# A change to a kernel

A Trainium2 kernel in raw Bass. Each change is traced through the code before it is run; then its result is given, and at the end why.

## The inputs

The reference program's inputs, by name, type and shape:

~~~text
x: float32 [2, 1024, 256]
cond_1024: float32 [2, 256]
L0_cond_w_q: float32 [256, 256]
L0_cond_b_q: float32 [256]
L0_cond_w_k: float32 [256, 256]
L0_cond_b_k: float32 [256]
L0_cond_w_v: float32 [256, 256]
L0_cond_b_v: float32 [256]
L0_cond_w_o: float32 [256, 256]
L0_cond_b_o: float32 [256]
L0_cond_w_f1: float32 [256, 1024]
L0_cond_b_f1: float32 [1024]
L0_cond_w_f2: float32 [1024, 256]
L0_cond_b_f2: float32 [256]
L0_cond_w_ada: float32 [256, 1536]
L0_cond_b_ada: float32 [1536]
~~~

## The kernel

This version passes the check below. Parts that the changes do not touch are left out, as marked.

~~~python
import math
from contextlib import ExitStack
import numpy as np
import concourse.bass as bass
from concourse import mybir
F32 = mybir.dt.float32
F16 = mybir.dt.float16
I32 = mybir.dt.int32
ALU = mybir.AluOpType
ACT = mybir.ActivationFunctionType
AX_X = mybir.AxisListType.X
P = 128
B, S, D, H, FF = 2, 1024, 256, 16, 1024
HD = D // H
KD = D // P
KF = FF // P
TILES = B * S // P
TB = TILES // B
CH = 2
HG = 4
RING = 3
QW = 512
GROUPS = B * (S // QW) * (H // HG)
KT = S // P
KTU = 2
UNITS = GROUPS * KT * KTU
UT = QW // P
LAYER_UNITS = TILES // UT
EPS = 1e-7
EPS2 = EPS * EPS
MAX_TANH = float(np.float32(1.0 - 1e-5))
A = math.atanh(MAX_TANH)
def _beta(a, b):
    return math.exp(math.lgamma(a) + math.lgamma(b) - math.lgamma(a + b))
C = _beta(HD / 2, 0.5) / _beta(D / 2, 0.5)
assert C * C > H and A * A / math.sqrt(HD) < 60
SH1, SC1, G1, SH2, SC2, G2 = range(6)
def _atanh_series():
    w = (0.5 - 0.5 * np.cos(np.pi * (np.arange(2000) + 0.5) / 2000)) / 9
    fit = np.polynomial.chebyshev.Chebyshev.fit(w, np.arctanh(np.sqrt(w)) / np.sqrt(w), 4)
    return [float(c) for c in fit.convert(kind=np.polynomial.Polynomial).coef]
ATANH = _atanh_series()
def group(g):
    n = H // HG
    return g // (2 * n), g // n % 2, g % n
def timeline():
    fill = {}
    def put(unit, *jobs):
        for job in jobs:
            fill.setdefault(int(unit), []).append(job)
    out = [("ada", i) for i in range(6)] + [("u_all", 0)]
    chunks = TB // CH
    out += [("uT", 0), ("za", 0), ("zv", 0), ("zb", 0)]
    fold = [[("foldT", i) for i in range(4)] + [("foldF", 0)], [("foldF", 1)], [("foldB", 0)], []]
    for c in range(chunks):
        out += [("split", c), ("parts", c)]
        out += fold[c]
        if c + 1 < chunks:
            out += [("uT", c + 1), ("za", c + 1), ("zv", c + 1), ("zb", c + 1)]
        out += [("qkT", 2 * c), ("qkT", 2 * c + 1)]
    out += [("stage", 0), ("sums_zero", 0)]
    put(1, ("x_stats", 1))
    put(5, ("x_norm", 1))
    for c, n in zip(range(chunks, 2 * chunks), PROJ_AT):
        for kind, later in PROJ_STEPS:
            put(n + later, (kind, c))
        put(n + QKT_STEPS[0], ("qkT", 2 * c))
        put(n + QKT_STEPS[1], ("qkT", 2 * c + 1))
    def layers(v, n, d):
        for kind, later in LAYER_STEPS:
            m = {"oT": 2, "y": 2, "u2T": 2, "ff": UT}.get(kind, 1)
            for i in range(m):
                put(n + (later + i * (2 if kind == "ff" else 1)) * d, (kind, m * v + i))
    for v, n in enumerate(LAYERS_AT):
        layers(v, n, LAYERS_PACE)
    layers(LAYER_UNITS - 1, UNITS + 8, 1)
    per = KT * KTU
    for n in range(UNITS):
        out.append(("exp", n))
        if n % KTU == KTU - 1 and n >= 2 * KTU - 1:
            out.append(("sums", n // KTU - 1))
        g = n // per
        if n % per == 3 and g:
            out.append(("acc", g - 1))
        if n % per == 2 and g + 1 < GROUPS:
            out.append(("stage", g + 1))
        if n % per == 6 and g:
            out.append(("accT", g - 1))
        out += fill.pop(n, [])
    out += [("sums", UNITS // KTU - 1), ("acc", GROUPS - 1), ("accT", GROUPS - 1)]
    for n in sorted(fill):
        out += fill[n]
    return out
PROJ_AT = (12, 38, 62, 86)
PROJ_STEPS = (("u", 0), ("u_sq", 2), ("uT", 4), ("za", 6), ("zv", 8), ("zb", 9), ("split", 11), ("parts", 14))
QKT_STEPS = (20, 22)
LAYER_STEPS = (("oT", 0), ("y", 2), ("gy", 4), ("mid", 7), ("mid_tanh", 9), ("x1", 10), ("x1_norm", 14),
               ("x1_rstd", 18), ("u2", 21), ("u2_norm", 24), ("u2T", 24), ("ff", 26), ("end", 33), ("end_y", 36),
               ("end_norm", 39), ("end_tanh", 42))
LAYERS_AT = (74, 138, 202)
LAYERS_PACE = 1.2
TIMELINE = timeline()
SCORES, SUMS = 2, 6
def bank_of(kind, n):
    early = n < TB // CH if kind in ("zb",) else n < TB
    return {
        "ada": lambda: SCORES + n, "uT": lambda: 0, "za": lambda: 1, "zv": lambda: 0,
        "zb": lambda: SUMS + 1 if early else 1, "foldT": lambda: SUMS, "foldF": lambda: SUMS,
        "foldB": lambda: SUMS, "qT": lambda: SCORES + 2 * (n % 2) if early else 0,
        "kT": lambda: SCORES + 1 + 2 * (n % 2) if early else 1, "accT": lambda: n % 2,
        "oT": lambda: n % 2, "y": lambda: n % 2, "u2T": lambda: n % 2, "ff": lambda: n % 2,
    }[kind]()
def uses_of_banks():
    at, count = {}, [0] * 8
    for kind, n in TIMELINE:
        keys = {"qkT": ("kT", "qT")}.get(kind, (kind,))
        if kind in ("ada", "uT", "za", "zv", "zb", "foldT", "foldF", "foldB", "qkT", "accT", "oT", "y", "u2T", "ff"):
            for key in keys:
                bank = bank_of(key, n)
                at[key, n] = (bank, count[bank])
                count[bank] += 1
    return at, count
BANK_USE, BANK_USES = uses_of_banks()
def build(nc, x, cond_t, w_ada, b_ada, w_qkv, b_qkv, w_o, b_o, w_f1, b_f1, b_f1_cols, w_f2, b_f2, out):
    with ExitStack() as ctx:
        def sb(name, shape, dt=F32):
            return ctx.enter_context(nc.sbuf_tensor(name, shape, dt))
        def sem(name):
            return ctx.enter_context(nc.semaphore(name))
        x_sb = sb("x_sb", [P, TILES, D])
        qT = sb("qT", [P, B, H // 2, S], F16)
        kT = sb("kT", [P, B, H // 2, S], F16)
        kz = sb("kz", [P, 2, HG, S], F16)
        v1 = sb("v1", [P, TILES, H, HD + 1])
        probs = sb("probs", [P, RING, HG, QW])
        attn0 = sb("attn0", [P, TB, D])
        accT = sb("accT", [P, QW])
# ... lines 138 to 151 left out
        uT = proj[:, 512:1024].rearrange("p (t k m) -> p t k m", t=CH, k=KD)
# ... lines 153 to 164 left out
        ada_sb = qT[:, 1].rearrange("p h s -> p (h s)").bitcast(F32)[:, 0:3072].rearrange("p (k n) -> p k n", k=KD)
# ... lines 166 to 172 left out
        def u_of(c):
            return u_batch[:, CH * c:CH * (c + 1)] if CH * c < TB else u_two
        at = [0]
        def cols(n):
            at[0] += n
            return small[:, at[0] - n:at[0]]
        stats = cols(2 * TILES).rearrange("p (t s) -> p t s", s=2)
        x_n2, x_rstd, b1_n2 = cols(TILES), cols(TILES), cols(1)
        cols(1)
        cond_sb = cols(KD * B).rearrange("p (k b) -> p k b", k=KD)
# ... lines 183 to 194 left out
        wk_ps = ctx.enter_context(nc.psum_tensor("wk_ps", [P, 2, 512], F32))
        sc_ps = ctx.enter_context(nc.psum_tensor("sc_ps", [P, 2, 2, QW], F32))
        acc_ps = ctx.enter_context(nc.psum_tensor("acc_ps", [P, 2, QW], F32))
        banks = [wk_ps[:, 0], wk_ps[:, 1], sc_ps[:, 0, 0], sc_ps[:, 0, 1], sc_ps[:, 1, 0], sc_ps[:, 1, 1],
                 acc_ps[:, 0], acc_ps[:, 1]]
        ld_x = [sem(f"ld_x{i}") for i in range(4)]
        ld_cond, ld_ada, ld_bada = sem("ld_cond"), sem("ld_ada"), sem("ld_bada")
        ld_qkv, ld_bqkv, ld_o, ld_bo = sem("ld_qkv"), sem("ld_bqkv"), sem("ld_o"), sem("ld_bo")
        ld_f1, ld_f2, ld_b1, ld_b1c, ld_b2 = sem("ld_f1"), sem("ld_f2"), sem("ld_b1"), sem("ld_b1c"), sem("ld_b2")
        consts = sem("consts")
        bank_full = [sem(f"bank{i}_full") for i in range(8)]
        bank_free = [sem(f"bank{i}_free") for i in range(8)]
        u_ready = sem("u_ready")
        usq_ready = sem("usq_ready")
        zsq_ready = sem("zsq_ready")
        parts_ready = sem("parts_ready")
        kz_ready = [sem(f"kz{i}_ready") for i in range(2)]
        sums_zeroed = sem("sums_zeroed")
        scores_ready = sem("scores_ready")
        probs_ready = sem("probs_ready")
        sums_done = sem("sums_done")
        acc_ready = sem("acc_ready")
        gy_ready = sem("gy_ready")
        ysq_ready = sem("ysq_ready")
        u2_ready, u2sq_ready = sem("u2_ready"), sem("u2sq_ready")
        norm_ready, tanh_ready = sem("norm_ready"), sem("tanh_ready")
        out_ready, stored = sem("out_ready"), sem("stored")
        b1sq_ready = sem("b1sq_ready")
        dve_chain, pool_chain, act_chain = sem("dve_chain"), sem("pool_chain"), sem("act_chain")
        block = ctx.enter_context(nc.Block())
        def full(eng, key, n):
            bank, use = BANK_USE[key, n]
            eng.wait_ge(bank_full[bank], use + 1)
            return banks[bank], bank_free[bank]
        def drained(eng, key, n):
            bank, use = BANK_USE[key, n]
            eng.wait_ge(bank_free[bank], use + 1)
        @block.sync
        def _(sp):
            sp.dma_start(cond_sb, cond_t).then_inc(ld_cond, 16)
            for i in range(2):
                sp.dma_start(x_sb[:, 4 * i:4 * i + 4], x[:, 4 * i:4 * i + 4]).then_inc(ld_x[i], 16)
            sp.dma_start(ada_sb, w_ada).then_inc(ld_ada, 16)
            sp.dma_start(wqkv_sb[:], w_qkv).then_inc(ld_qkv, 16)
            sp.dma_start(w1_sb, w_f1).then_inc(ld_f1, 16)
            sp.dma_start(w2w1[:, :, 0:D], w_f2).then_inc(ld_f2, 16)
            for i in range(2, 4):
                sp.dma_start(x_sb[:, 4 * i:4 * i + 4], x[:, 4 * i:4 * i + 4]).then_inc(ld_x[i], 16)
            sp.dma_start(wo_sb[:], w_o).then_inc(ld_o, 16)
            for kind, n in TIMELINE:
                if kind == "stage":
                    b, _, hg = group(n)
                    if n == 0:
                        sp.wait_ge(consts, 4)
                    if n >= 2:
                        sp.wait_ge(scores_ready, KTU * KT * (n - 1))
                    for t in range(TB * b, TB * (b + 1)):
                        drained(sp, "kT", t)
                    for odd in range(2):
                        rows = slice(64 * odd, 64 * odd + 64)
                        sp.dma_start(kz[rows, n % 2, odd::2], kT[rows, b, 2 * hg:2 * hg + 2]).then_inc(kz_ready[n % 2], 16)
                elif kind == "end_tanh":
                    sp.wait_ge(out_ready, n + 1)
                    sp.dma_start(out[:, UT * n:UT * (n + 1)], u2).then_inc(stored, 16)
            sp.wait_ge(stored, 16 * LAYER_UNITS)
        @block.gpsimd
        def _(pool):
            n = 0
            for t in (identf, ident):
                pool.memset(t[:], 0.0).then_inc(pool_chain, 1)
                n += 1
                pool.wait_ge(pool_chain, n)
                pool.affine_select(out=t[:], in_=t[:], compare_op=ALU.not_equal, fill=1.0, base=0,
                                   pattern=[[-1, P]], channel_multiplier=1).then_inc(consts, 1)
            pool.memset(v1[:, :, :, HD:HD + 1], 1.0).then_inc(consts, 1)
            pool.memset(kz[:].bitcast(F32), 0.0).then_inc(consts, 1)
        @block.scalar
        def _(act):
            act.dma_start(bada_sb, b_ada.partition_broadcast(P)).then_inc(ld_bada, 16)
            act.dma_start(bqkv_sb[:], b_qkv.partition_broadcast(P)).then_inc(ld_bqkv, 16)
            act.dma_start(b1c_sb, b_f1_cols).then_inc(ld_b1c, 16)
# ... lines 276 to 278 left out
            def square(a, junk, total):
                return act.activation(junk, a, ACT.Square, accum_out=total)
            def copy(o, key, n):
                bank, freed = full(act, key, n)
                if o.dtype == F16:
                    bank = bank.bitcast(F16)
                if len(o.shape) == 3:
                    bank = bank.rearrange("p (h m) -> p h m", m=o.shape[2])
                act.activation(o, bank, ACT.Copy).then_inc(freed, 1)
            chain = 0
            tanhs = 0
            for kind, n in TIMELINE:
# ... lines 291 to 315 left out
                elif kind == "exp":
                    kt = n // KTU
                    act.wait_ge(scores_ready, n + 1)
                    if n % KTU == 0 and kt >= RING:
                        act.wait_ge(sums_done, kt - RING + 1)
                    act.activation(probs[:, kt % RING, 2 * (n % 2):2 * (n % 2) + 2], sc_ps[:, n % 2],
                                   ACT.Exp, scale=1.0 / math.sqrt(HD)).then_inc(probs_ready, 1)
                elif kind == "mid":
                    act.wait_ge(gy_ready, 2 * n + 1)
# ... lines 325 to 351 left out
        def _(pe):
            def take(key, n):
                bank, use = BANK_USE[key, n]
                if use:
                    pe.wait_ge(bank_free[bank], use)
                return banks[bank], bank_full[bank]
            def product(o, lhs, rhs):
                for k in range(KD):
                    mm = pe.matmul(o, lhs(k), rhs(k), start=(k == 0), stop=(k == KD - 1))
                return mm
            def turn(bank, tiles):
                i = 0
                for tile in tiles:
                    for k in range(KD):
                        mm = pe.transpose(bank[:, P * i:P * (i + 1)], tile[:, P * k:P * (k + 1)], identf[:])
                        i += 1
                return mm
            for kind, n in TIMELINE:
                if kind == "ada":
                    if n == 0:
                        pe.wait_ge(ld_cond, 16)
                        pe.wait_ge(ld_ada, 16)
                    bank, filled = take(kind, n)
                    product(bank, lambda k: cond_sb[:, k, n // 3:n // 3 + 1].to_broadcast([P, P]),
                            lambda k: ada_sb[:, k, 512 * (n % 3):512 * (n % 3 + 1)]).then_inc(filled, 1)
                elif kind == "foldT":
                    if n == 0:
                        pe.wait_ge(ld_f1, 16)
# ... lines 380 to 384 left out
                    mm.then_inc(filled, 1)
                elif kind in ("foldF", "foldB"):
                    bank, filled = take(kind, n)
                    if n == 0:
                        pe.wait_ge(ld_f2, 16)
                        pe.wait_ge(ld_b1c, 16)
                    for f in range(KF):
                        lhs = (w2w1[:, f, D + P * n:D + P * (n + 1)] if kind == "foldF"
                               else b1c_sb[:, f:f + 1].to_broadcast([P, P]))
                        mm = pe.matmul(bank, lhs, w2w1[:, f], start=(f == 0), stop=(f == KF - 1))
                    mm.then_inc(filled, 1)
                elif kind == "uT":
                    bank, filled = take(kind, n)
                    pe.wait_ge(u_ready, CH * (n + 1))
                    if n == 0:
                        pe.wait_ge(consts, 4)
                    turn(bank, [u_of(n)[:, t] for t in range(CH)]).then_inc(filled, 1)
                elif kind == "za":
                    if n == 0:
                        pe.wait_ge(ld_qkv, 16)
                    drained(pe, "uT", n)
                    bank, filled = take("za", n)
                    product(bank, lambda k: uT[:, 0, k], lambda k: wqkv_sb[:, k, 0:2 * D]).then_inc(filled, 1)
                elif kind == "zv":
                    bank, filled = take("zv", n)
                    for t in range(CH):
                        mm = product(bank[:, D * t:D * (t + 1)], lambda k: uT[:, t, k],
                                     lambda k: wqkv_sb[:, k, 2 * D:3 * D])
                    mm.then_inc(filled, 1)
                elif kind == "zb":
                    bank, filled = take("zb", n)
                    product(bank, lambda k: uT[:, 1, k], lambda k: wqkv_sb[:, k, 0:2 * D]).then_inc(filled, 1)
                elif kind == "qkT":
                    pe.wait_ge(parts_ready, n // CH + 1)
                    for parts, key in ((k_parts, "kT"), (q_parts, "qT")):
                        bank, filled = take(key, n)
                        for h in range(H // 2):
                            h0 = H * (n % CH) + 2 * h
                            mm = pe.transpose(bank.bitcast(F16)[:, P * h:P * (h + 1)],
                                              parts[:, h0:h0 + 2].rearrange("p h s e -> p (h s e)"), ident[:])
                        mm.then_inc(filled, 1)
                elif kind == "exp":
                    g, kt = n // (KT * KTU), n // KTU % KT
                    b, qh, hg = group(g)
                    if n == 0:
                        for i in range(SCORES, SUMS):
                            pe.wait_ge(bank_free[i], BANK_USES[i])
                    if n % (KT * KTU) == 0:
                        pe.wait_ge(kz_ready[g % 2], 32 * (g // 2 + 1))
                    if n >= 2:
                        pe.wait_ge(probs_ready, n - 1)
                    for j in range(2):
                        mm = pe.matmul(sc_ps[:, n % 2, j], kz[:, g % 2, 2 * (n % 2) + j, P * kt:P * (kt + 1)],
                                       qT[:, b, 2 * hg + n % 2, QW * qh:QW * (qh + 1)], start=True, stop=True)
                    mm.then_inc(scores_ready, 1)
                elif kind == "sums":
                    g, kt = n // KT, n % KT
                    b, _, hg = group(g)
                    pe.wait_ge(probs_ready, KTU * (n + 1))
                    if n == 0:
                        pe.wait_ge(sums_zeroed, 1)
                    if kt == 0 and g >= 2:
                        pe.wait_ge(acc_ready, g - 1)
                    for j in range(HG):
                        mm = pe.matmul(acc_ps[32 * j:32 * j + HD + 1, g % 2], v1[:, TB * b + kt, HG * hg + j],
                                       probs[:, n % RING, j], start=(kt == 0), stop=(kt == KT - 1),
                                       tile_position=(0, 32 * j))
                    mm.then_inc(sums_done, 1)
                elif kind == "accT":
                    bank, filled = take(kind, n)
                    pe.wait_ge(acc_ready, n + 1)
                    for t in range(UT):
                        mm = pe.transpose(bank[:, P * t:P * (t + 1)], accT[:, P * t:P * (t + 1)], identf[:])
                    mm.then_inc(filled, 1)
                elif kind == "oT":
                    drained(pe, "accT", (H // HG) * (n // 2 + 1) - 1)
                    bank, filled = take(kind, n)
                    turn(bank, [attn[2 * n // TB][:, (2 * n + t) % TB] for t in range(2)]).then_inc(filled, 1)
                elif kind == "y":
                    if n == 0:
                        pe.wait_ge(ld_o, 16)
                    drained(pe, "oT", n)
                    bank, filled = take(kind, n)
                    for t in range(2):
                        mm = product(bank[:, D * t:D * (t + 1)], lambda k: tT[:, 2 * (n % 2) + t, k],
                                     lambda k: wo_sb[:, k])
                    mm.then_inc(filled, 1)
                elif kind == "u2T":
# ... lines 473 to 475 left out
                elif kind == "ff":
# ... lines 477 to 479 left out
                    bank, filled = take(kind, n)
                    product(bank, lambda k: tT[:, n % UT, k], lambda k: fg[:, k]).then_inc(filled, 1)
        @block.vector
        def _(dve):
            count = [0]
            def mark(ins):
                count[0] += 1
                ins.then_inc(dve_chain, 1)
                return count[0]
            def after(n):
                dve.wait_ge(dve_chain, n)
            def link(ins):
                after(mark(ins))
            def tt(o, a, b, op):
                return dve.tensor_tensor(o, a, b, op)
            def ts(o, a, s1, op1, s2=None, op2=None):
                if op2 is None:
                    return dve.tensor_scalar(o, a, s1, None, op1)
                return dve.tensor_scalar(o, a, s1, s2, op1, op2)
            def stt(o, a, s, b, op1, op2):
                return dve.scalar_tensor_tensor(o, a, s, b, op1, op2)
            dumps = [0, 0]
            def dot(a, b, o):
                if dumps[-2]:
                    after(dumps[-2])
                ins = dve.tensor_tensor_reduce(dump[:, len(dumps) % 2], a, b, 1.0, 0.0, ALU.mult, ALU.add, o)
                dumps.append(mark(ins))
                return dumps[-1]
            def rsqrt(y, a, t):
                link(ts(y.bitcast(I32), a.bitcast(I32), -0.5, ALU.mult, float(0x5F3759DF), ALU.add))
                for _ in range(3):
                    link(tt(t, y, y, ALU.mult))
                    link(stt(t, t, -0.5, a, ALU.mult, ALU.mult))
                    link(stt(y, t, 1.5, y, ALU.add, ALU.mult))
# ... lines 514 to 535 left out
            def row_norm(st, n2, w):
                t1, t2, n, s = (t[:, 0:w] for t in rowt[0:4])
                mean, var = st[:, :, 0], st[:, :, 1]
                link(tt(t1, mean, mean, ALU.mult))
                link(tt(t1, t1, var, ALU.add))
                mark(ts(n2, t1, float(D), ALU.mult))
                link(ts(t1, t1, float(D), ALU.mult, EPS2, ALU.max))
                rsqrt(t2, t1, n)
                link(tt(n, t1, t2, ALU.mult))
                link(ts(n, n, MAX_TANH, ALU.min))
                atanh(s, n, w)
            def row_rstd(st, rstd, w):
                t1, t2, n, s = (t[:, 0:w] for t in rowt[0:4])
                link(tt(s, s, t2, ALU.mult))
                link(tt(t1, s, s, ALU.mult))
                link(tt(t1, t1, st[:, :, 1], ALU.mult))
                link(ts(t1, t1, 1e-6, ALU.add))
                rsqrt(t2, t1, n)
                link(tt(rstd, s, t2, ALU.mult))
            def row_stats(st, rows, w):
                last = [mark(dve.bn_stats(bn[:, t], rows[:, t])) for t in range(w)]
                for t in range(w):
                    after(last[t])
                    last[t] = mark(dve.bn_aggr(st[:, t], bn[:, t]))
                after(last[-1])
            def clip(r, n2, t):
                link(ts(n2, n2, EPS2, ALU.max))
                rsqrt(r, n2, t)
                link(ts(r, r, A, ALU.mult, 1.0, ALU.min))
            def modulate(o, rows, st, rstd, scale, shift, w, u_sem, each):
                first = []
                for t in range(w + 1):
                    if t < w:
                        first.append(mark(stt(o(t), rows(t), st(t), scale, ALU.subtract, ALU.mult)))
                    if t:
                        after(first[t - 1])
                        row = stt(o(t - 1), o(t - 1), rstd(t - 1), shift, ALU.mult, ALU.add)
                        if each or t == w:
                            row.then_inc(u_sem, 1)
                        else:
                            mark(row)
            def mobius_norm():
                link(ts(s12, s12, EPS2, ALU.max))
                rsqrt(rs12, s12, ts12)
                mark(ts(r_, r_, A, ALU.mult, 1.0, ALU.min))
                link(tt(n_, s2, r_s2, ALU.mult))
                link(tt(n_, n_, r_, ALU.mult))
                ts(tanh_in, n_, EPS, ALU.max).then_inc(norm_ready, 1)
            def mobius_factors(x2, tanhs):
# ... lines 585 to 601 left out
                link(tt(b_, b_, t_, ALU.mult))
            dve.wait_ge(ld_bada, 16)
            for part in (SC1, SC2):
                mark(ts(bada_sb[:, D * part:D * (part + 1)], bada_sb[:, D * part:D * (part + 1)], 1.0, ALU.add))
            for i in range(2):
                dve.wait_ge(ld_x[i], 16)
            row_stats(stats[:, 0:TB], x_sb[:, 0:TB], TB)
            row_norm(stats[:, 0:TB], x_n2[:, 0:TB], TB)
            row_rstd(stats[:, 0:TB], x_rstd[:, 0:TB], TB)
            tanhs = 0
            for kind, n in TIMELINE:
                if kind == "ada":
                    bank, freed = full(dve, kind, n)
                    tt(mods[:, n // 3, 2 * (n % 3):2 * (n % 3) + 2].rearrange("p m d -> p (m d)"), bank,
                       bada_sb[:, 512 * (n % 3):512 * (n % 3 + 1)], ALU.add).then_inc(freed, 1)
                elif kind == "x_stats":
                    for i in range(2 * n, 2 * n + 2):
                        dve.wait_ge(ld_x[i], 16)
                    row_stats(stats[:, TB * n:TB * (n + 1)], x_sb[:, TB * n:TB * (n + 1)], TB)
                elif kind == "x_norm":
                    row_norm(stats[:, TB * n:TB * (n + 1)], x_n2[:, TB * n:TB * (n + 1)], TB)
                    row_rstd(stats[:, TB * n:TB * (n + 1)], x_rstd[:, TB * n:TB * (n + 1)], TB)
                elif kind in ("u_all", "u"):
                    w, dst = (TB, u_batch) if kind == "u_all" else (CH, u_two)
                    t0 = 0 if kind == "u_all" else CH * n
                    b = t0 // TB
                    if kind == "u_all":
                        for i in range(6):
                            drained(dve, "ada", i)
                    modulate(lambda t: dst[:, t], lambda t: x_sb[:, t0 + t], lambda t: stats[:, t0 + t, 0:1],
                             lambda t: x_rstd[:, t0 + t:t0 + t + 1], mods[:, b, SC1], mods[:, b, SH1], w,
                             u_ready, True)
                    if kind == "u_all":
                        dve.wait_ge(usq_ready, TB)
                        clip(ru, usq, clip_t)
                elif kind == "u_sq":
                    dve.wait_ge(usq_ready, CH * (n + 1))
                    clip(ru[:, 0:CH], usq[:, 0:CH], clip_t[:, 0:CH])
                elif kind == "uT" and CH * n >= TB:
                    bank, freed = full(dve, kind, n)
                    dve.tensor_copy(uT.rearrange("p t k m -> p (t k m)"), bank).then_inc(freed, 1)
                elif kind in ("za", "zv", "zb"):
                    if n == 0:
                        dve.wait_ge(ld_bqkv, 16)
                    t0 = CH * n if CH * n < TB else 0
                    bank, freed = full(dve, kind, n)
                    if kind == "za":
                        if n:
                            after(values)
                        stt(z[:, 0, 0:2 * D], bank, ru[:, t0:t0 + 1], bqkv_sb[:, 0:2 * D],
                            ALU.mult, ALU.add).then_inc(freed, 1)
                    elif kind == "zv":
                        mark(stt(z[:, 0, 2 * D:], bank[:, 0:D], ru[:, t0:t0 + 1], bqkv_sb[:, 2 * D:],
                                 ALU.mult, ALU.add))
                        stt(z[:, 1, 2 * D:], bank[:, D:2 * D], ru[:, t0 + 1:t0 + 2], bqkv_sb[:, 2 * D:],
                            ALU.mult, ALU.add).then_inc(freed, 1)
                    else:
                        stt(z[:, 1, 0:2 * D], bank, ru[:, t0 + 1:t0 + 2], bqkv_sb[:, 0:2 * D],
                            ALU.mult, ALU.add).then_inc(freed, 1)
                elif kind == "split":
                    if n:
                        after(values)
                    nh = CH * 3 * H
                    for t in range(CH):
                        dve.wait_ge(zsq_ready, CH * n + t + 1)
                        link(dve.tensor_reduce(ss[:, 3 * H * t:3 * H * (t + 1)],
                                               sq[:, t].rearrange("p (h e) -> p h e", e=HD), AX_X, ALU.add))
                    link(dve.tensor_reduce(ss[:, nh:], ss[:, 0:nh].rearrange("p (s h) -> p s h", h=H), AX_X, ALU.add))
                    link(ts(ss, ss, EPS2, ALU.max))
                    rsqrt(rn, ss, split_t)
                    link(ts(rn[:, nh:], rn[:, nh:], C * A, ALU.mult, C, ALU.min))
                    link(stt(ss[:, 0:nh].rearrange("p (s h) -> p s h", h=H),
                             rn[:, 0:nh].rearrange("p (s h) -> p s h", h=H), A,
                             rn[:, nh:].unsqueeze(2).to_broadcast([P, CH * 3, H]), ALU.mult, ALU.min))
                elif kind == "parts":
                    f = ss[:, 0:CH * 3 * H].rearrange("p (t h) -> p t h", t=CH)
                    qk = [mark(tt(z[:, t, 0:2 * D].rearrange("p (h e) -> p h e", e=HD),
                                  z[:, t, 0:2 * D].rearrange("p (h e) -> p h e", e=HD),
                                  f[:, t, 0:2 * H].unsqueeze(2).to_broadcast([P, 2 * H, HD]), ALU.mult))
                          for t in range(CH)]
                    his = []
                    for t in range(CH):
                        after(qk[t])
                        for s, parts in ((0, q_parts), (1, k_parts)):
                            his.append(mark(dve.tensor_copy(
                                parts[:, H * t:H * (t + 1), 0],
                                z[:, t, D * s:D * (s + 1)].rearrange("p (h e) -> p h e", e=HD))))
                    los = []
                    for t in range(CH):
                        for s, parts, lo in ((0, q_parts, 2), (1, k_parts, 1)):
                            after(his[2 * t + s])
                            los.append(mark(tt(parts[:, H * t:H * (t + 1), lo],
                                               z[:, t, D * s:D * (s + 1)].rearrange("p (h e) -> p h e", e=HD),
                                               parts[:, H * t:H * (t + 1), 0], ALU.subtract)))
                    mark(dve.tensor_copy(q_parts[:, :, 1], q_parts[:, :, 0]))
                    after(los[-1])
                    mark(dve.tensor_copy(q_parts[:, :, 3], q_parts[:, :, 2]))
                    dve.tensor_copy(k_parts[:, :, 2:4], k_parts[:, :, 0:2]).then_inc(parts_ready, 1)
                    for t in range(CH):
                        values = mark(tt(v1[:, CH * n + t, :, 0:HD], z[:, t, 2 * D:3 * D].rearrange("p (h e) -> p h e", e=HD),
                                f[:, t, 2 * H:3 * H].unsqueeze(2).to_broadcast([P, H, HD]), ALU.mult))
                elif kind == "qkT" and n >= TB:
                    for key, dst in (("kT", kT), ("qT", qT)):
                        bank, freed = full(dve, key, n)
                        dve.tensor_copy(dst[:, 1, :, P * (n - TB):P * (n - TB + 1)],
                                        bank.bitcast(F16).rearrange("p (h m) -> p h m", m=P)).then_inc(freed, 1)
                elif kind == "sums_zero":
                    for i in range(SUMS, 8):
                        dve.wait_ge(bank_free[i], BANK_USES[i])
                    dve.memset(acc_ps[:], 0.0).then_inc(sums_zeroed, 1)
                elif kind == "acc":
                    dve.wait_ge(sums_done, KT * (n + 1))
                    if n:
                        full(dve, "accT", n - 1)
                    dve.tensor_copy(accT[:], acc_ps[:, n % 2]).then_inc(acc_ready, 1)
                elif kind == "accT":
                    b, qh, hg = group(n)
                    bank, freed = full(dve, kind, n)
                    rows = bank.rearrange("p (t h e) -> p t h e", h=HG, e=32)
                    link(dve.reciprocal(rden, rows[:, :, :, HD]))
                    o = attn[b][:, UT * qh:UT * (qh + 1), HG * HD * hg:HG * HD * (hg + 1)]
                    tt(o.rearrange("p t (h e) -> p t h e", e=HD), rows[:, :, :, 0:HD],
                       rden.unsqueeze(3).to_broadcast([P, UT, HG, HD]), ALU.mult).then_inc(freed, 1)
                elif kind in ("oT", "u2T"):
                    bank, freed = full(dve, kind, n)
                    dve.tensor_copy(tT[:, 2 * (n % 2):2 * (n % 2) + 2].rearrange("p t k m -> p (t k m)"), bank
                                    ).then_inc(freed, 1)
                elif kind == "y":
                    if n == 0:
                        dve.wait_ge(ld_bo, 16)
                    bank, freed = full(dve, kind, n)
                    mark(stt(y_sb[:, 2 * (n % 2)], bank[:, 0:D], 1.0 / C, bo_sb[:], ALU.mult, ALU.add))
                    stt(y_sb[:, 2 * (n % 2) + 1], bank[:, D:], 1.0 / C, bo_sb[:], ALU.mult, ALU.add).then_inc(freed, 1)
                elif kind == "gy":
                    drained(dve, "y", 2 * n + 1)
                    b = UT * n // TB
                    tt(x1, y_sb, mods[:, b, G1].unsqueeze(1).to_broadcast([P, UT, D]), ALU.mult).then_inc(gy_ready, 1)
                    dve.wait_ge(gy_ready, 2 * n + 1)
                    for t in range(UT):
# ... lines 741 to 772 left out
                elif kind == "ff":
# ... lines 774 to 777 left out
                    dve.tensor_tensor_reduce(dump[:, 0], u2[:, t], bank[:, D:2 * D], 1.0, 0.0, ALU.mult, ALU.add,
                                             d1[:, t:t + 1]).then_inc(freed, 1)
                    drained(dve, kind, n)
                elif kind == "end":
# ... lines 782 to 791 left out
                elif kind == "end_y":
# ... lines 793 to 799 left out
                    after(rows[-1])
                    tt(gz, y_sb, mods[:, b, G2].unsqueeze(1).to_broadcast([P, UT, D]), ALU.mult).then_inc(gy_ready, 1)
                    dve.wait_ge(gy_ready, 2 * n + 2)
                    for t in range(UT):
# ... lines 804 to 819 left out
def kernel(x, cond_1024, L0_cond_w_q, L0_cond_b_q, L0_cond_w_k, L0_cond_b_k, L0_cond_w_v, L0_cond_b_v,
# ... lines 821 to 823 left out
    from concourse.bass_utils import run_bass_kernel_spmd
    def rows(w):
        w = np.asarray(w)
        return np.ascontiguousarray(w.reshape(-1, P, w.shape[-1]).transpose(1, 0, 2))
# ... lines 828 to 841 left out
    ap = {k: nc.dram_tensor(k, a.shape, mybir.dt.from_np(a.dtype), kind="ExternalInput").ap()
          for k, a in arrays.items()}
    out = nc.dram_tensor("out_x", (P, TILES, D), F32, kind="ExternalOutput").ap()
# ... lines 845 to 850 left out
~~~

## The check

Each version is built for the chip and then run in the instruction-level simulator with its race detector on. The run must end, and the outputs must be finite and agree with the reference within bounds. A version can fail by a data race, a semaphore race, a deadlock, NaN or inf, wrong values, a read of memory that it has not written, or a refusal by the build. The simulator fills memory that was never written with NaN and refuses most reads of bytes that still belong to an earlier tile.

## Change 1, to the kernel above

~~~diff
--- before.py
+++ after.py
@@ -43,25 +43,41 @@
 def group(g):
     n = H // HG
     return g // (2 * n), g // n % 2, g % n
+def key_tile_order():
+    first = [(g, kt) for part in (range(0, 4), range(4, 6), range(6, KT)) for g in range(2) for kt in part]
+    return first + [(g, kt) for g in range(2, GROUPS) for kt in range(KT)]
+ORDER = key_tile_order()
+LAST = [ORDER.index((g, KT - 1)) for g in range(GROUPS)]
+STAGES = [(g, *part) for part in ((0, 4), (4, 6), (6, KT)) for g in range(2)] + \
+    [(g, 0, KT) for g in range(2, GROUPS)]
 def timeline():
     fill = {}
     def put(unit, *jobs):
         for job in jobs:
             fill.setdefault(int(unit), []).append(job)
-    out = [("ada", i) for i in range(6)] + [("u_all", 0)]
-    chunks = TB // CH
-    out += [("uT", 0), ("za", 0), ("zv", 0), ("zb", 0)]
-    fold = [[("foldT", i) for i in range(4)] + [("foldF", 0)], [("foldF", 1)], [("foldB", 0)], []]
-    for c in range(chunks):
-        out += [("split", c), ("parts", c)]
-        out += fold[c]
-        if c + 1 < chunks:
-            out += [("uT", c + 1), ("za", c + 1), ("zv", c + 1), ("zb", c + 1)]
-        out += [("qkT", 2 * c), ("qkT", 2 * c + 1)]
-    out += [("stage", 0), ("sums_zero", 0)]
-    put(1, ("x_stats", 1))
-    put(5, ("x_norm", 1))
-    for c, n in zip(range(chunks, 2 * chunks), PROJ_AT):
+    out = [("ada", 0), ("ada_add", 0)] + [("ada", i) for i in range(1, 6)] + [("u_all", 0)]
+    out += [("uT", 0), ("za", 0), ("zv", 0), ("zb", 0)] + [("ada_add", i) for i in range(1, 6)]
+    out += [("split", 0), ("parts", 0)]
+    out += [("foldT", i) for i in range(4)]
+    out += [("uT", 1), ("za", 1), ("zv", 1), ("zb", 1), ("foldF", 0), ("qkT", 0), ("qkT", 1)]
+    out += [("split", 1), ("parts", 1), ("foldF", 1), ("foldB", 0)]
+    out += [("uT", 2), ("za", 2), ("zv", 2), ("zb", 2), ("qkT", 2), ("qkT", 3)]
+    out += [("stage", 0), ("stage", 1), ("sums_zero", 0)]
+    put(0, ("split", 2))
+    put(4, ("parts", 2))
+    put(6, ("uT", 3))
+    put(7, ("za", 3))
+    put(8, ("zv", 3))
+    put(9, ("zb", 3))
+    put(10, ("qkT", 4))
+    put(11, ("qkT", 5), ("stage", 2), ("stage", 3))
+    put(12, ("split", 3))
+    put(14, ("parts", 3))
+    put(21, ("qkT", 6))
+    put(22, ("qkT", 7), ("stage", 4), ("stage", 5))
+    put(23, ("x_stats", 1))
+    put(25, ("x_norm", 1))
+    for c, n in zip(range(TB // CH, TILES // CH), PROJ_AT):
         for kind, later in PROJ_STEPS:
             put(n + later, (kind, c))
         put(n + QKT_STEPS[0], ("qkT", 2 * c))
@@ -74,24 +90,23 @@
     for v, n in enumerate(LAYERS_AT):
         layers(v, n, LAYERS_PACE)
     layers(LAYER_UNITS - 1, UNITS + 8, 1)
-    per = KT * KTU
     for n in range(UNITS):
         out.append(("exp", n))
         if n % KTU == KTU - 1 and n >= 2 * KTU - 1:
             out.append(("sums", n // KTU - 1))
-        g = n // per
-        if n % per == 3 and g:
-            out.append(("acc", g - 1))
-        if n % per == 2 and g + 1 < GROUPS:
-            out.append(("stage", g + 1))
-        if n % per == 6 and g:
-            out.append(("accT", g - 1))
+        for g in range(GROUPS):
+            if n == KTU * LAST[g] + 5:
+                out.append(("acc", g))
+            if n == KTU * LAST[g] + 8:
+                out.append(("accT", g))
+            if g >= 2 and n == KTU * LAST[g - 2] + 4:
+                out.append(("stage", STAGES.index((g, 0, KT))))
         out += fill.pop(n, [])
     out += [("sums", UNITS // KTU - 1), ("acc", GROUPS - 1), ("accT", GROUPS - 1)]
     for n in sorted(fill):
         out += fill[n]
     return out
-PROJ_AT = (12, 38, 62, 86)
+PROJ_AT = (31, 54, 77, 100)
 PROJ_STEPS = (("u", 0), ("u_sq", 2), ("uT", 4), ("za", 6), ("zv", 8), ("zb", 9), ("split", 11), ("parts", 14))
 QKT_STEPS = (20, 22)
 LAYER_STEPS = (("oT", 0), ("y", 2), ("gy", 4), ("mid", 7), ("mid_tanh", 9), ("x1", 10), ("x1_norm", 14),
@@ -102,9 +117,9 @@
 TIMELINE = timeline()
 SCORES, SUMS = 2, 6
 def bank_of(kind, n):
-    early = n < TB // CH if kind in ("zb",) else n < TB
+    early = n < 2 if kind == "zb" else n < 4
     return {
-        "ada": lambda: SCORES + n, "uT": lambda: 0, "za": lambda: 1, "zv": lambda: 0,
+        "ada": lambda: SUMS + 1 if n == 0 else SCORES + n - 1, "uT": lambda: 0, "za": lambda: 1, "zv": lambda: 0,
         "zb": lambda: SUMS + 1 if early else 1, "foldT": lambda: SUMS, "foldF": lambda: SUMS,
         "foldB": lambda: SUMS, "qT": lambda: SCORES + 2 * (n % 2) if early else 0,
         "kT": lambda: SCORES + 1 + 2 * (n % 2) if early else 1, "accT": lambda: n % 2,
@@ -198,7 +213,8 @@
         banks = [wk_ps[:, 0], wk_ps[:, 1], sc_ps[:, 0, 0], sc_ps[:, 0, 1], sc_ps[:, 1, 0], sc_ps[:, 1, 1],
                  acc_ps[:, 0], acc_ps[:, 1]]
         ld_x = [sem(f"ld_x{i}") for i in range(4)]
-        ld_cond, ld_ada, ld_bada = sem("ld_cond"), sem("ld_ada"), sem("ld_bada")
+        ld_cond, ld_bada = sem("ld_cond"), sem("ld_bada")
+        ld_ada = [sem(f"ld_ada{i}") for i in range(3)]
         ld_qkv, ld_bqkv, ld_o, ld_bo = sem("ld_qkv"), sem("ld_bqkv"), sem("ld_o"), sem("ld_bo")
         ld_f1, ld_f2, ld_b1, ld_b1c, ld_b2 = sem("ld_f1"), sem("ld_f2"), sem("ld_b1"), sem("ld_b1c"), sem("ld_b2")
         consts = sem("consts")
@@ -208,7 +224,8 @@
         usq_ready = sem("usq_ready")
         zsq_ready = sem("zsq_ready")
         parts_ready = sem("parts_ready")
-        kz_ready = [sem(f"kz{i}_ready") for i in range(2)]
+        kz_ready = [sem(f"kz{i}_ready") for i in range(6)]
+        values_ready = sem("values_ready")
         sums_zeroed = sem("sums_zeroed")
         scores_ready = sem("scores_ready")
         probs_ready = sem("probs_ready")
@@ -229,12 +246,16 @@
         def drained(eng, key, n):
             bank, use = BANK_USE[key, n]
             eng.wait_ge(bank_free[bank], use + 1)
+        def kz_sem(stage):
+            return kz_ready[stage if stage < 6 else STAGES[stage][0] % 2]
         @block.sync
         def _(sp):
             sp.dma_start(cond_sb, cond_t).then_inc(ld_cond, 16)
             for i in range(2):
                 sp.dma_start(x_sb[:, 4 * i:4 * i + 4], x[:, 4 * i:4 * i + 4]).then_inc(ld_x[i], 16)
-            sp.dma_start(ada_sb, w_ada).then_inc(ld_ada, 16)
+            for i in range(3):
+                sp.dma_start(ada_sb[:, :, 512 * i:512 * (i + 1)], w_ada[:, :, 512 * i:512 * (i + 1)]
+                             ).then_inc(ld_ada[i], 16)
             sp.dma_start(wqkv_sb[:], w_qkv).then_inc(ld_qkv, 16)
             sp.dma_start(w1_sb, w_f1).then_inc(ld_f1, 16)
             sp.dma_start(w2w1[:, :, 0:D], w_f2).then_inc(ld_f2, 16)
@@ -243,16 +264,18 @@
             sp.dma_start(wo_sb[:], w_o).then_inc(ld_o, 16)
             for kind, n in TIMELINE:
                 if kind == "stage":
-                    b, _, hg = group(n)
+                    g, t0, t1 = STAGES[n]
+                    b, _, hg = group(g)
                     if n == 0:
                         sp.wait_ge(consts, 4)
-                    if n >= 2:
-                        sp.wait_ge(scores_ready, KTU * KT * (n - 1))
-                    for t in range(TB * b, TB * (b + 1)):
-                        drained(sp, "kT", t)
+                    if g >= 2:
+                        sp.wait_ge(scores_ready, KTU * (LAST[g - 2] + 1))
+                    for t in range(t0, t1):
+                        drained(sp, "kT", TB * b + t)
                     for odd in range(2):
                         rows = slice(64 * odd, 64 * odd + 64)
-                        sp.dma_start(kz[rows, n % 2, odd::2], kT[rows, b, 2 * hg:2 * hg + 2]).then_inc(kz_ready[n % 2], 16)
+                        sp.dma_start(kz[rows, g % 2, odd::2, P * t0:P * t1],
+                                     kT[rows, b, 2 * hg:2 * hg + 2, P * t0:P * t1]).then_inc(kz_sem(n), 16)
                 elif kind == "end_tanh":
                     sp.wait_ge(out_ready, n + 1)
                     sp.dma_start(out[:, UT * n:UT * (n + 1)], u2).then_inc(stored, 16)
@@ -370,7 +393,8 @@
                 if kind == "ada":
                     if n == 0:
                         pe.wait_ge(ld_cond, 16)
-                        pe.wait_ge(ld_ada, 16)
+                    if n < 3:
+                        pe.wait_ge(ld_ada[n], 16)
                     bank, filled = take(kind, n)
                     product(bank, lambda k: cond_sb[:, k, n // 3:n // 3 + 1].to_broadcast([P, P]),
                             lambda k: ada_sb[:, k, 512 * (n % 3):512 * (n % 3 + 1)]).then_inc(filled, 1)
@@ -424,13 +448,14 @@
                                               parts[:, h0:h0 + 2].rearrange("p h s e -> p (h s e)"), ident[:])
                         mm.then_inc(filled, 1)
                 elif kind == "exp":
-                    g, kt = n // (KT * KTU), n // KTU % KT
+                    g, kt = ORDER[n // KTU]
                     b, qh, hg = group(g)
                     if n == 0:
                         for i in range(SCORES, SUMS):
                             pe.wait_ge(bank_free[i], BANK_USES[i])
-                    if n % (KT * KTU) == 0:
-                        pe.wait_ge(kz_ready[g % 2], 32 * (g // 2 + 1))
+                    for i, (sg, t0, _) in enumerate(STAGES):
+                        if n % KTU == 0 and (g, kt) == (sg, t0):
+                            pe.wait_ge(kz_sem(i), 32 * (g // 2 + 1) if g >= 2 else 32)
                     if n >= 2:
                         pe.wait_ge(probs_ready, n - 1)
                     for j in range(2):
@@ -438,13 +463,15 @@
                                        qT[:, b, 2 * hg + n % 2, QW * qh:QW * (qh + 1)], start=True, stop=True)
                     mm.then_inc(scores_ready, 1)
                 elif kind == "sums":
-                    g, kt = n // KT, n % KT
+                    g, kt = ORDER[n]
                     b, _, hg = group(g)
                     pe.wait_ge(probs_ready, KTU * (n + 1))
                     if n == 0:
                         pe.wait_ge(sums_zeroed, 1)
                     if kt == 0 and g >= 2:
                         pe.wait_ge(acc_ready, g - 1)
+                    if g in (0, GROUPS // 2) and kt % CH == 0:
+                        pe.wait_ge(values_ready, (TB * b + kt) // CH + 1)
                     for j in range(HG):
                         mm = pe.matmul(acc_ps[32 * j:32 * j + HD + 1, g % 2], v1[:, TB * b + kt, HG * hg + j],
                                        probs[:, n % RING, j], start=(kt == 0), stop=(kt == KT - 1),
@@ -610,8 +637,8 @@
             row_rstd(stats[:, 0:TB], x_rstd[:, 0:TB], TB)
             tanhs = 0
             for kind, n in TIMELINE:
-                if kind == "ada":
-                    bank, freed = full(dve, kind, n)
+                if kind == "ada_add":
+                    bank, freed = full(dve, "ada", n)
                     tt(mods[:, n // 3, 2 * (n % 3):2 * (n % 3) + 2].rearrange("p m d -> p (m d)"), bank,
                        bada_sb[:, 512 * (n % 3):512 * (n % 3 + 1)], ALU.add).then_inc(freed, 1)
                 elif kind == "x_stats":
@@ -626,8 +653,7 @@
                     t0 = 0 if kind == "u_all" else CH * n
                     b = t0 // TB
                     if kind == "u_all":
-                        for i in range(6):
-                            drained(dve, "ada", i)
+                        drained(dve, "ada", 0)
                     modulate(lambda t: dst[:, t], lambda t: x_sb[:, t0 + t], lambda t: stats[:, t0 + t, 0:1],
                              lambda t: x_rstd[:, t0 + t:t0 + t + 1], mods[:, b, SC1], mods[:, b, SH1], w,
                              u_ready, True)
@@ -647,7 +673,7 @@
                     bank, freed = full(dve, kind, n)
                     if kind == "za":
                         if n:
-                            after(values)
+                            dve.wait_ge(values_ready, n)
                         stt(z[:, 0, 0:2 * D], bank, ru[:, t0:t0 + 1], bqkv_sb[:, 0:2 * D],
                             ALU.mult, ALU.add).then_inc(freed, 1)
                     elif kind == "zv":
@@ -660,7 +686,7 @@
                             ALU.mult, ALU.add).then_inc(freed, 1)
                 elif kind == "split":
                     if n:
-                        after(values)
+                        dve.wait_ge(values_ready, n)
                     nh = CH * 3 * H
                     for t in range(CH):
                         dve.wait_ge(zsq_ready, CH * n + t + 1)
@@ -697,9 +723,11 @@
                     after(los[-1])
                     mark(dve.tensor_copy(q_parts[:, :, 3], q_parts[:, :, 2]))
                     dve.tensor_copy(k_parts[:, :, 2:4], k_parts[:, :, 0:2]).then_inc(parts_ready, 1)
-                    for t in range(CH):
-                        values = mark(tt(v1[:, CH * n + t, :, 0:HD], z[:, t, 2 * D:3 * D].rearrange("p (h e) -> p h e", e=HD),
-                                f[:, t, 2 * H:3 * H].unsqueeze(2).to_broadcast([P, H, HD]), ALU.mult))
+                    values = [tt(v1[:, CH * n + t, :, 0:HD], z[:, t, 2 * D:3 * D].rearrange("p (h e) -> p h e", e=HD),
+                                 f[:, t, 2 * H:3 * H].unsqueeze(2).to_broadcast([P, H, HD]), ALU.mult)
+                              for t in range(CH)]
+                    mark(values[0])
+                    values[1].then_inc(values_ready, 1)
                 elif kind == "qkT" and n >= TB:
                     for key, dst in (("kT", kT), ("qT", qT)):
                         bank, freed = full(dve, key, n)
@@ -710,7 +738,7 @@
                         dve.wait_ge(bank_free[i], BANK_USES[i])
                     dve.memset(acc_ps[:], 0.0).then_inc(sums_zeroed, 1)
                 elif kind == "acc":
-                    dve.wait_ge(sums_done, KT * (n + 1))
+                    dve.wait_ge(sums_done, LAST[n] + 1)
                     if n:
                         full(dve, "accT", n - 1)
                     dve.tensor_copy(accT[:], acc_ps[:, n % 2]).then_inc(acc_ready, 1)
~~~

### Trace

1. Inventory, in diff order.
- New `ORDER`, `LAST`, `STAGES`: groups 0 and 1 are interleaved by key-tile parts 0-3, 4-5, 6-7.
- `timeline()`: `ada_add` is split from `ada`, chunks 2 and 3 move partly into attention, and `acc`, `accT`, `stage` are placed from `LAST`.
- `PROJ_AT` becomes (31, 54, 77, 100).
- `bank_of`: early `zb` is n<2, early qT/kT is n<4, `ada` uses bank 7 and then 2..6.
- Semaphores: three `ld_ada`, six `kz_ready`, one `values_ready`.
- SP: three `w_ada` DMAs; stages copy tile ranges of kT into kz.
- PE: `ada`, `exp` and `sums` follow the new waits and `ORDER`.
- DVE: `ada_add`, one `drained` instead of six, `values_ready` replaces `after(values)`, and `acc` waits `LAST[n] + 1`.

2. Order arithmetic. Positions 0-3 are g0, 4-7 g1, 8-9 g0, 10-11 g1, 12-13 g0, 14-15 g1, so `LAST` = 13, 15, 23, ..., 127. `STAGES` has six entries for g0/g1, and g≥2 has index g+4. `acc` falls at 31, 35, 51, ...; `accT` at 34, 38, 54, .... For g=15 the `acc` unit is 259, beyond 255, so only the tail emits it; g=14 falls at 243 and 246. No job is doubled or lost.

3. Banks. Bank 7 has ada 0, zb 0, zb 1: three uses. Bank 6 has ada 5, four foldT, two foldF, foldB: eight. Banks 2..5 each have one ada and two early q or k uses. `uses_of_banks` ignores `ada_add`, while `full(dve, "ada", n)` uses the right key. All these uses precede `sums_zero` and exp 0, so `bank_free[i], BANK_USES[i]` can be met. Do late transposes strike the score banks? qkT 4..7 takes banks 0 and 1 because `early` is n < 4. It does not.

4. Start on DVE. `u_all` reads `mods[:, 0, SC1]` and SH1, columns 0:512, produced by ada 0 alone, and `drained(dve, "ada", 0)` covers them. The b=1 modulation at unit 31 reads ada 3's result with no direct wait. Is it ordered? `link` waits on later DVE instructions lie between, in `split` 0 onward; the Trainium skill describes VectorE's queue as strict FIFO, and a completion increment of a later instruction covers the earlier one. Step closed on those chained waits, not on issue order alone.
PE: foldT 0 needs ada_add 5 in bank 6; DVE reaches it after zb 0, which PE issues before foldT. No cycle. `ld_ada[n]` for n<3 covers the slices that n≥3 reuses.

5. bada_sb is now read by ada_add 1..5 after z has been written by chunk 0, and u_batch is read by uT 3 at unit 6, after exp writes begin in probs. Whether either overlays z or probs is decided in lines left out (138 to 172). The printed lines show no such overlap, so this remains a doubt only.

6. Attention begin. Exp 0 reads qT tiles 0..3 (qh=0) and kz columns 0:512. The waits on banks 2..5 cover qT and kT 0..3, and `kz_sem(0)` reaches 32 from two DMAs of 16. Position 4 (exp 8) waits stage 1; position 8 (exp 16) stage 2; position 12 (exp 24) stage 4. Stages 2 and 3 sit at unit 11 after qkT 5, stages 4 and 5 at 22 after qkT 7. Columns 512:768 and 768:1024 are disjoint from what PE reads meanwhile.

7. Reuse of kz. Stage 6 (g=2, unit 30) waits `scores_ready` 28, that is exps 0..27, which hold all of g0 (positions 0..13). It adds 32 to `kz_ready[0]`, and PE waits 32*(2//2+1) = 64. g=3 waits `scores_ready` 32 and then `kz_ready[1]` 64. Could g=4 fill a count early? Its stage needs all scores of g=2, which follow the 64. No mixed increment.
g=8 is staged at unit 114 but kT 15 comes at 100+22 = 122. SP simply waits; qkT 15 depends on no later SP work, and PE issues it before exp 128. Late, but no hang.

8. qT for qh=1, tiles 4..7, first read at exp 64. PE's takes of bank 0 for accT 0 (34) and uT 4 (35) need qT 7 drained. For b=1, g=8 reads tiles 8..11, and stage 12's wait for kT 15 implies those earlier DVE copies. Correction: that is stage index g+4 = 12, the g=8 entry. g=12 comes after further takes of bank 0.

9. Values. v1 is written during attention. `sums` for g=0 at kt 0, 2, 4, 6 waits `values_ready` 1, 2, 3, 4; g1 follows the same parts. sums 8 is at unit 19, after parts 2 at 4; sums 12 at 27, after parts 3 at 14. For g=8, counts 5..8; parts 7 is at 114, before unit 131. Only `values[1]` increments: `values[0]` precedes it on strict FIFO VectorE, so the count covers both tiles. za n and split n wait for count n, the same event as the old `values`.

10. q_parts and k_parts. The `parts` branch itself has no printed wait for PE's transposes of chunk n. Has the order changed? qkT 4, 5 stand at 10, 11 before split 3 at 12, and qkT 2, 3 stand before split 2, as formerly. What ACT does before `zsq_ready` is in lines left out (291 to 315); the relative timeline is unchanged.

11. PSUM sums. g0 accumulates in bank 6, g1 in bank 7, and four j in four quadrants. The skill's zero region is bank × quadrant, so interleaved groups cannot clear each other's bits. acc 0 waits sums_done 14 (sums 13 at unit 29, acc at 31) and copies bank 6 while PE writes bank 7. sums 16 (g=2, unit 35) waits acc_ready 1; sums 24 waits 2. acc 1 at 35 waits accT 0 of unit 34. Each wait looks backward on the timeline.

12. Ring and layers. exp 6 waits sums_done 1 (sums 0 at unit 3); `probs[:, n % RING]` pairs with position n, same as `ORDER[n]`. accT 3 at 70 precedes layer 0 at 74; accT 7 at 134 precedes 138. Projection now runs to unit 122 beside layer 0's late steps (to 124); whether their buffers overlap is in omitted lines.

13. uT and u_two. uT 3 on ACT waits for PE's transpose, issued after zb 2, and matmuls complete in order. x_stats 1 at 23 and x_norm at 25 precede u 4 at 31.

14. Weighing. No printed line fails. The riskiest new access is PE reading v1 during attention, closed by `pe.wait_ge(values_ready, (TB * b + kt) // CH + 1)`. Remaining doubt is hidden overlays with extended lifetimes (bada_sb, u_batch, layer buffers), which would show as a race or wrong values. The forecast is a pass.

Verdict before the run: it passes the check (chance of passing: 77 in 100).

### Result

The version passed the check.

## Why change 1 passed

A near version failed with a data race:

~~~text
RaceCondition: Single-core race (core 0)
READ(v1) without proper synchronization with prior op WRITE(v1) which is DVE instruction #244, but this READ is only synchronized with DVE instructions through #243.
Prior Instruction I-3881 : DVE TensorTensor out=[dt.float32@v1_set+1632:[[4352, 128], [17, 16], [1, 16]]] in=[dt.float32@proj_set+1536:[[4608, 128], [1, 256]], dt.float32@small_set+270:[[664, 128], [1, 16], [0, 16]]] op=AluOpType.mult  update:S[dve_chain]++1
[cut]
~~~

From that version to this one:

~~~diff
--- before.py
+++ after.py
@@ -226,4 +226,5 @@
         parts_ready = sem("parts_ready")
         kz_ready = [sem(f"kz{i}_ready") for i in range(6)]
+        values_ready = sem("values_ready")
         sums_zeroed = sem("sums_zeroed")
         scores_ready = sem("scores_ready")
@@ -470,4 +471,6 @@
                     if kt == 0 and g >= 2:
                         pe.wait_ge(acc_ready, g - 1)
+                    if g in (0, GROUPS // 2) and kt % CH == 0:
+                        pe.wait_ge(values_ready, (TB * b + kt) // CH + 1)
                     for j in range(HG):
                         mm = pe.matmul(acc_ps[32 * j:32 * j + HD + 1, g % 2], v1[:, TB * b + kt, HG * hg + j],
@@ -671,5 +674,5 @@
                     if kind == "za":
                         if n:
-                            after(values)
+                            dve.wait_ge(values_ready, n)
                         stt(z[:, 0, 0:2 * D], bank, ru[:, t0:t0 + 1], bqkv_sb[:, 0:2 * D],
                             ALU.mult, ALU.add).then_inc(freed, 1)
@@ -684,5 +687,5 @@
                 elif kind == "split":
                     if n:
-                        after(values)
+                        dve.wait_ge(values_ready, n)
                     nh = CH * 3 * H
                     for t in range(CH):
@@ -721,7 +724,9 @@
                     mark(dve.tensor_copy(q_parts[:, :, 3], q_parts[:, :, 2]))
                     dve.tensor_copy(k_parts[:, :, 2:4], k_parts[:, :, 0:2]).then_inc(parts_ready, 1)
-                    for t in range(CH):
-                        values = mark(tt(v1[:, CH * n + t, :, 0:HD], z[:, t, 2 * D:3 * D].rearrange("p (h e) -> p h e", e=HD),
-                                f[:, t, 2 * H:3 * H].unsqueeze(2).to_broadcast([P, H, HD]), ALU.mult))
+                    values = [tt(v1[:, CH * n + t, :, 0:HD], z[:, t, 2 * D:3 * D].rearrange("p (h e) -> p h e", e=HD),
+                                 f[:, t, 2 * H:3 * H].unsqueeze(2).to_broadcast([P, H, HD]), ALU.mult)
+                              for t in range(CH)]
+                    mark(values[0])
+                    values[1].then_inc(values_ready, 1)
                 elif kind == "qkT" and n >= TB:
                     for key, dst in (("kT", kT), ("qT", qT)):
~~~

The easiest place to break is PE's read of v1. Chunks 2 and 3 now run their `parts` inside attention, units 4 and 14, after `sums_zero`. In the kernel before, all four first-batch `parts` preceded `sums_zero`, so the wait `pe.wait_ge(sums_zeroed, 1)` also covered their v1 writes. Now it covers only chunks 0 and 1.

The near version's message names a write at v1+1632. A v1 tile holds 16 × 17 = 272 elements, so this is tile 6: chunk 3, first value product, DVE #244. The read was synchronized through #243, which is likely the k_parts copy just before it, whose `parts_ready` PE awaits in qkT 6. The reader is cut from the message; likely it is sums 12 (g=0, kt=6) at unit 27. No printed PE wait between units 14 and 27 meets a DVE increment later than #243.

The passing version adds `values[1].then_inc(values_ready, 1)` and `pe.wait_ge(values_ready, (TB * b + kt) // CH + 1)`, which is count 4 for sums 12. `values[0]` precedes `values[1]` on one engine, whose queue the Trainium skill's page "PSUM — Partial Sum Buffer" calls strict FIFO. The deciding rule comes from the message: a read must be synchronized with the writing engine through the instruction that wrote, not only through the one before it. The simulator passed this version; a chip run is not run.

The trace in hindsight. Step 9 decided it: it matched counts 1 to 4 to kt 0, 2, 4, 6 and set sums 12 at unit 27 against parts 3 at 14. Step 14 named the same read and line.

Step 6 is false in "Exp 0 reads qT tiles 0..3 (qh=0) and kz columns 0:512": exp 0 reads `P * kt:P * (kt + 1)`, columns 0:128. The range 0:512 belongs to all four key tiles of that part; the finding is unaffected.

Steps 5 and 12 left overlays of bada_sb, u_batch and the layer buffers to omitted lines, and step 10 left ACT's part in guarding q_parts there. The pass settles these for the simulator only.

To carry over. When producers move past a one-time event such as `sums_zero` that consumers wait on, check for each moved write, here v1 tiles 4 to 7, that its reader waits on an increment on that write or on a later compute instruction or drain of the same engine, rather than on an earlier one like `parts_ready`.
